# A change to a kernel

A Trainium2 kernel in raw Bass for eight cores. Each change is traced through the code before it is run; then its result is given, and at the end why.

## The inputs

From the reference program:

~~~python
kernel_name = 'mk_sandwich_d2_jaxref_1024_3e81e3'
~~~

The reference program's inputs, by name, type and shape, before any split over the cores:

~~~text
L0_attn_x: float32 [8, 4096, 1024]
L0_attn_gamma: float32 [1024]
L0_attn_w_qkv: float32 [3072, 1024]
L0_attn_w_out: float32 [1024, 1024]
L0_ffn_rhs: float32 [1024, 1024]
L1_attn_gamma: float32 [1024]
L1_attn_w_qkv: float32 [3072, 1024]
L1_attn_w_out: float32 [1024, 1024]
L1_ffn_qweights: int32 [6, 1024, 1024]
L1_ffn_scales: float32 [6, 1024, 64]
L1_ffn_biases: float32 [6, 1024]
L1_ffn_lora_a: float32 [6, 32, 1024]
L1_ffn_lora_b: float32 [6, 1024, 32]
L1_ffn_ln_gamma: float32 [3, 1024]
L1_ffn_ln_beta: float32 [3, 1024]
~~~

## The kernel

This version passes the check below. Parts that the changes do not touch are left out, as marked.

~~~python
import numpy as np
import ml_dtypes
import concourse.bass as bass
import concourse.mybir as mybir
from concourse.bass_utils import run_bass_kernel_spmd
F32 = mybir.dt.float32
BF16 = mybir.dt.bfloat16
I32 = mybir.dt.int32
AF = mybir.ActivationFunctionType
ALU = mybir.AluOpType
AX = mybir.AxisListType
BF = ml_dtypes.bfloat16
SEQ = 4096
D = 1024
NT = SEQ // 128
# ... lines 16 to 25 left out
class Prog:
# ... lines 27 to 56 left out
        self.vc = 0
# ... lines 58 to 64 left out
    def add(self, eng, fn, waits=(), inc=None, dma=False, chain=True):
# ... lines 66 to 73 left out
        for s, _ in ws:
# ... lines 75 to 79 left out
    def barrier(self):
        ws = [(s, self.c(s)) for s in self.counts if self.c(s) > 0]
        for eng in self.ENGINES:
            self.add(eng, _nop, waits=ws)
# ... lines 84 to 88 left out
                    def f(eng):
                        hw = {}
                        own = {}
                        for (e, fn, waits, incs, dma, chain) in steps:
                            if e != name:
                                continue
                            pend = []
                            if name != "tensor" and chain:
                                for (s, v) in own.items():
                                    if v > hw.get(s, 0):
                                        pend.append((s, v))
                                        hw[s] = v
                            for (s, v) in waits:
                                if v > hw.get(s, 0):
                                    pend.append((s, v))
                                    hw[s] = v
                            for (s, v) in pend[:-1]:
                                eng.wait_ge(self.sems[s], v)
                            inst = fn(eng)
                            if pend:
                                s, v = pend[-1]
                                inst._wait_ge(self.sems[s], v)
                            for (s, a) in incs:
                                inst.then_inc(self.sems[s], a)
                                if not dma:
                                    own[s] = own.get(s, 0) + a
# ... lines 115 to 131 left out
        self.epscol = A("epscol", [128, 1], F32)
        assert self.off <= nc.sbuf_top, f"SBUF over budget: {self.off}"
        self.ps2 = [nc.alloc_psum_tensor(f"pp{i}", [128, 1024], F32) for i in range(4)]
        self.pf = [self.ps2[i // 2][:, i % 2 * 512:(i % 2 + 1) * 512] for i in range(6)]
# ... lines 136 to 163 left out
    p.vc = p.c("vc")
def engine_queues(p):
    def PE(fn, *waits, inc=False):
        p.add("tensor", fn, waits=[w for w in waits if w], inc="mm" if inc else None)
        return ("mm", p.c("mm"))
    def DV(fn, *waits):
        return ("ve", p.add("vector", fn, waits=[w for w in waits if w], inc="ve"))
    def AC(fn, *waits):
        return ("ae", p.add("scalar", fn, waits=[w for w in waits if w], inc="ae", chain=False))
    def GP(fn, *waits):
        return ("ge", p.add("gpsimd", fn, waits=[w for w in waits if w], inc="ge"))
    def DMA(out, in_, sem, *waits):
        v = p.add("sync", lambda e: e.dma_start(out=out, in_=in_),
                  waits=[w for w in waits if w], inc=sem, dma=True, chain=False)
        return (sem, v)
    return PE, DV, AC, GP, DMA
def rsqrt_eps(DV, var, y, vh, t, *waits):
    DV(lambda e: e.tensor_scalar(vh, var, 1e-5, -0.5, ALU.add, ALU.mult), *waits)
    DV(lambda e: e.tensor_scalar(y.bitcast(I32), vh.bitcast(I32), -0.5, 519526879.0,
                                 ALU.mult, ALU.add))
    for _ in range(3):
        DV(lambda e: e.scalar_tensor_tensor(t, y, y, vh, ALU.mult, ALU.mult))
        tok = DV(lambda e: e.tensor_scalar(y, t, 1.5, y, ALU.add, ALU.mult))
    return tok
def quantise_rhs(p, M, S, io, free):
    rhsT, rhs, rrow, rq = io["rhsT"], io["rhs"], io["rrow"], io["rq"]
    PE, DV, AC, GP, DMA = engine_queues(p)
    rb_free = None
    for o in range(NF):
        for hf in (0, 1):
# ... lines 194 to 201 left out
    for k, c in ((0, S.rsc), (1, S.rin)):
        st = ("rr", p.add("sync", lambda e, k=k, c=c: e.dma_start(
            out=rrow[k].rearrange("(o p) -> p o", p=128), in_=c[:], allow_slow_non_contiguous=True),
            waits=[d], inc="rr", dma=True, chain=False))
# ... lines 206 to 218 left out
def fold_weights(p, M, S, io):
    qwT, scT, laN, lbT, wfold = (io[k] for k in ("qwT", "scT", "laN", "lbT", "wfold"))
    PE, DV, AC, GP, DMA = engine_queues(p)
# ... lines 222 to 228 left out
    q_free, s_free, o_free = [None] * 2, [None] * 2, [None] * 2
# ... lines 230 to 238 left out
    def dequant(n):
# ... lines 240 to 242 left out
        a = AC(lambda e: e.activation(qf, S.fqi[:, s, :], AF.Identity, bias=S.neg1[:],
                                      scale=1.0 / 7.5), d1, neg1_ok)
        s_free[s] = mul[n] = GP(lambda e: e.tensor_mul(qf, qf, S.fsc[:, s, :]), a, d2)
# ... lines 246 to 256 left out
        for hf in (0, 1):
# ... lines 258 to 273 left out
    for _ in range(4):
# ... lines 275 to 282 left out
def centre_biases(p, M, S, io, free):
    PE, DV, AC, GP, DMA = engine_queues(p)
    rb_free = None
    for i in range(3):
        for hf in (0, 1):
# ... lines 288 to 292 left out
        DV(lambda e: e.tensor_scalar(S.fws[:, 1:2], S.fws[:, 0:1], 1.0 / D, None, ALU.mult))
        DV(lambda e, i=i: e.tensor_scalar(M.bc[:, i, :], M.bcol[:, 2 * i, :], S.fws[:, 1:2], None,
                                          ALU.subtract), ("dc", p.dc))
class AttnMem:
    def __init__(self, nc, base):
# ... lines 298 to 300 left out
        def put(name, shape, dt, at=None):
            nonlocal off
            size = int(np.prod(shape[1:])) * {F32: 4, BF16: 2, I32: 4}[dt]
            o = off if at is None else at
            t = nc.alloc_sbuf_tensor_at("s_" + name, shape, dt, offset=o)
            if at is None:
                off += (size + 31) & ~31
            assert o + size <= self.end, (name, o + size, self.end)
            self.at[name] = o
            return t, o
        self.kT, okT = put("kT", [128, 8, 4096], BF16)
        self.v, ov = put("v", [128, 32, 1024], BF16)
        self.bst, _ = put("bst", [128, 2, 2, 6], F32)
        self.mv, _ = put("mv", [128, 2, 2], F32)
        self.r8, _ = put("r8", [128, 4], F32)
        self.y8, _ = put("y8", [128, 4], F32)
        self.t8, _ = put("t8", [128, 4], F32)
        self.cf, _ = put("cf", [128, 2, 2], F32)
        self.kmax, _ = put("kmax", [128, 8, 8], F32)
        self.qmax, _ = put("qmax", [128, 8, 8], F32)
        self.negM, _ = put("negM", [128, 8, 8], F32)
        self.gq, _ = put("gq", [128, 8], F32)
        self.sel, _ = put("sel", [128, 2, 128], BF16)
        self.rmx, _ = put("rmx", [128, 8], F32)
        self.rsc, _ = put("rsc", [128, 8], F32)
        self.rin, _ = put("rin", [128, 8], F32)
        self.eps, _ = put("eps", [128, 32], F32)
        self.fws, _ = put("fws", [128, 2], F32)
        self.neg1, _ = put("neg1", [128, 1], F32)
# ... lines 330 to 335 left out
        self.prep, opr = put("prep", [128, 2, 1024], BF16)
        self.sq, _ = put("sq", [128, 4, 512], BF16)
# ... lines 338 to 340 left out
        self.fqi, _ = put("fqi", [128, 2, 1024], I32, at=oxn)
        self.fqf, _ = put("fqf", [128, 2, 1024], F32, at=oxn)
        self.fsc, _ = put("fsc", [128, 2, 1024], F32, at=ox)
        self.fla, _ = put("fla", [32, 1024], BF16, at=ox + 8192)
        self.flb, _ = put("flb", [32, 1024], BF16, at=ox + 10240)
        self.fo, _ = put("fo", [128, 2, 1024], BF16, at=opr)
# ... lines 347 to 350 left out
        self.q, _ = put("q", [128, 2, 8, 512], BF16, at=oxn)
        self.feat, _ = put("feat", [128, 2, 8, 512], BF16, at=owk)
        self.probs, _ = put("probs", [128, 4, 1024], BF16, at=oq)
        self.dl, _ = put("dl", [128, 2, 1024], F32, at=oq)
        self.rb, _ = put("rb", [128, 512], F32, at=owv + 8192)
        self.ri, _ = put("ri", [128, 1024], F32, at=owv + 12288)
        self.rq, _ = put("rq", [128, 512], BF16, at=owv + 10240)
        self.y, _ = put("y", [128, 2, 1024], F32, at=opr)
        self.rcp, _ = put("rcp", [128, 2, 512], F32, at=owv)
        self.hi, _ = put("hi", [128, 512], BF16, at=owv + 4096)
        self.lo, _ = put("lo", [128, 512], BF16, at=owv + 5120)
        self.qb, _ = put("qb", [128, 1024], BF16, at=owv + 6144)
        pc = owv + 11264
        self.pst, _ = put("pst", [128, 2, 6], F32, at=pc)
        self.pmv, _ = put("pmv", [128, 2, 2], F32, at=pc + 64)
        self.pc, _ = put("pc", [128, 2, 8], F32, at=pc + 96)
def emit_attn(p, M, S, io, layer, made=None, side=None, side_A=None, q1=None, ahead=None):
    x_src, x_dst = io["x_src"], io["x_dst"]
    wqkvT, woutT, qspill = io["wqkvT"], io["woutT"], io["qspill"]
    gc = M.gcol[:, layer, :]
    PE, DV, AC, GP, DMA = engine_queues(p)
    pf = [t[:] for t in M.pf]
    DV(lambda e: e.memset(S.sel[:, 0, :], 1.0 / 32.0))
    sel_ok = DV(lambda e: e.memset(S.sel[:, 1, :], 1.0 / 128.0))
# ... lines 375 to 390 stand in the diff
            d = DV(lambda e, i=i: e.bn_aggr(S.mv[:, i, :], S.bst[:, i, :, :]))
        r8, y8, cf = S.r8, S.y8, S.cf
        AC(lambda e: e.activation(r8[:, 0:2], S.mv[:, :, 1], AF.Sqrt), d)
        a = AC(lambda e: e.activation(r8[:, 2:4], S.mv[:, :, 1], AF.Sqrt, bias=M.epscol[:]), d,
               ("vc", p.vc))
        DV(lambda e: e.reciprocal(y8[:, 0:2], r8[:, 2:4]), a)
        DV(lambda e: e.tensor_mul(r8[:, 0:2], r8[:, 0:2], y8[:, 0:2]))
        DV(lambda e: e.tensor_scalar(r8[:, 0:2], r8[:, 0:2], 32.0, 1e-12, ALU.mult, ALU.max))
        DV(lambda e: e.reciprocal(r8[:, 0:2], r8[:, 0:2]))
        DV(lambda e: e.scalar_tensor_tensor(cf[:, :, 1], r8[:, 0:2], 32.0, y8[:, 0:2], ALU.mult,
# ... lines 401 to 412 stand in the diff
        C, i, s = t // 4, t % 2, (t // 4) % 2
        for j in range(NF):
            tok = PE(lambda e, j=j, i=i: e.transpose(
                M.pb[i][:, j, :], S.prep[:, i, j * 128:(j + 1) * 128], M.ident_bf[:]),
                *((applied[t], pb_free[i], ("dc", p.dc)) if j == 0 else ()), inc=(j == NF - 1))
        prep_free[i] = tok
# ... lines 419 to 425 left out
    def load_w(m, off, tiles, *waits):
        for fi in tiles:
            w_in[m, fi] = DMA(stage(m, fi)[:], wqkvT[fi * 128:(fi + 1) * 128, off:off + D],
                              f"sw{m}{fi}", *waits)
    def cast_w(m, fi, eng):
        wb, g = ((S.wk, gc), (S.wq, S.gq), (S.wv, gc))[m]
        src = stage(m, fi)
        if eng == "v":
            tok = DV(lambda e: e.tensor_scalar(wb[:, fi, :], src[:], g[:, fi:fi + 1], None, ALU.mult),
                     w_in[m, fi], gq_ok)
        elif eng == "a":
            tok = AC(lambda e: e.activation(wb[:, fi, :], src[:], AF.Copy, scale=g[:, fi:fi + 1]),
                     w_in[m, fi], gq_ok)
        else:
            tok = GP(lambda e: e.tensor_scalar(wb[:, fi, :], src[:], g[:, fi:fi + 1], 0.0, ALU.mult,
                                               ALU.add), w_in[m, fi], gq_ok)
# ... lines 442 to 448 stand in the diff
        transposes(0)
        transposes(1)
        load_w(1, 0, range(8))
        prep_stats(2)
        transposes(2)
        transposes(3)
# ... lines 455 to 469 left out
    def load_q(qt):
        q_in[qt] = DMA(S.q[:, qt % 2, :, :], qspill[qt], f"sq{qt % 2}", q_free[qt % 2], q_store[qt])
    def load_wo(tiles, *waits):
        for fi in tiles:
            wo_in[fi] = DMA(S.wost[fi][:], woutT[fi * 128:(fi + 1) * 128, :], f"sw0{fi}", *waits)
    def centre_wo(fi, wq_free):
        for hf in (0, 1):
            DV(lambda e, hf=hf: e.bn_stats(
                S.bst[:, 0, hf, :], S.wost[fi][:, hf * 512:(hf + 1) * 512]), wo_in[fi])
        DV(lambda e: e.bn_aggr(S.mv[:, 0, :], S.bst[:, 0, :, :]))
        return DV(lambda e: e.tensor_scalar(
            S.wo[:, fi, :], S.wost[fi][:], S.mv[:, 0, 0:1], None, ALU.subtract), wq_free)
    def guards():
        for C in range(1, NQ):
            DV(lambda e, C=C: e.tensor_max(S.kmax[:, :, C], S.kmax[:, :, C], S.kmax[:, :, C - 1]))
        DV(lambda e: e.tensor_scalar(S.negM[:], S.qmax[:], -0.5 * C1, None, ALU.mult))
        return DV(lambda e: e.scalar_tensor_tensor(S.negM[:], S.kmax[:], -0.5 / C1, S.negM[:],
                                                   ALU.mult, ALU.add))
    for C in range(NQ):
# ... lines 489 to 493 left out
        def norm(i):
            nonlocal nn
            b = nn % 2
            mv = PE(lambda e, i=i, b=b: e.matmul(pf[4 + b], M.ones128[:], S.sq[:, i % 4, :],
                                                 start=True, stop=True, skip_group_check=True),
                    sq_tok[i], nrm_free[b], ("vc", p.vc), inc=True)
            sq_free[i % 4] = mv
            dst = S.kmax if i < 8 else S.qmax
            nrm_free[b] = DV(lambda e, i=i, b=b, C=C: e.reduce_max(
                dst[:, i % 8, C:C + 1], pf[4 + b], axis=AX.X), mv)
            nn += 1
        for g in range(24):
# ... lines 506 to 509 left out
            for fi in range(NF):
                if g < 16:
                    fn = lambda e, b=b, fi=fi, o=o, wb=wb, xn=xn: e.matmul(
                        pf[b], wb[:, fi, o * 128:(o + 1) * 128], xn[:, fi, :],
                        start=(fi == 0), stop=(fi == NF - 1))
                else:
                    tt, hf = o // 2, o % 2
                    fn = lambda e, b=b, fi=fi, tt=tt, hf=hf, xn=xn: e.matmul(
                        pf[b], xn[:, fi, tt * 128:(tt + 1) * 128],
# ... lines 519 to 521 left out
            if g < 8:
                ev = AC(lambda e, o=o, b=b, C=C: e.activation(
                    S.kT[:, o, C * 512:(C + 1) * 512], pf[b], AF.Copy), tok, kt_free if C == NQ - 1 else None,
                    *(cast_all if C else ()))
                sq_tok[g] = GP(lambda e, o=o, C=C: e.tensor_mul(
# ... lines 527 to 586 left out
    for _ in extra:
        pass
    if side_A:
        done = [(s, p.c(s)) for s in ("ve", "fo0", "fo1")]
        for eng in ("sync", "vector", "gpsimd"):
            p.add(eng, _nop, waits=done)
# ... lines 593 to 599 left out
    PO = [M.pb32[0][:], M.pb32[1][:]]
    st = {"rs": nrm_free[0], "misc": nrm_free[1], "hl": None}
    s_free = [(grp_free[0], grp_free[1]), (grp_free[2], grp_free[3])]
    po_free = [pb_free[0], pb_free[1]]
# ... lines 604 to 627 left out
        tok = AC(lambda e, b=b, w=w, sl=sl, h=h, qt=qt: e.activation(
            S.probs[:, sl, 0:w], PS[b][:, 0:w], AF.Exp, bias=S.negM[:, h, qt:qt + 1], scale=1.0),
            s_tok[i], negM_ok, probs_free[sl])
        s_free[b] = (tok,)
# ... lines 632 to 637 left out
    def emit_AV(i, ready):
        qt, h, pr = steps[i]
        po, sl = PO[h % 2], i % 4
# ... lines 641 to 688 left out
    xb_in, xb_free = {}, [wo_ok] * 3
    x_free_A = list(x_free)
# ... lines 691 to 695 left out
    def out_group(qt, n):
        tt, hf = n // 2, n % 2
# ... lines 698 to 706 left out
        st["misc"] = DV(lambda e: e.tensor_copy(S.y[:, ys, hf * 512:(hf + 1) * 512], MISC), y_free[ys])
        if hf == 1:
            ag = aggregate(t)
            queue(t, (4, lambda: scale_of(t, ag)), (6, lambda: residual(t, S.y[:, ys, :])))
            if q1 is not None:
                stats, root, centre, scale, integers = quantise(t, S.x[:, t % 3, :], x_done)
                queue(t, (8, stats), (10, centre), (12, root), (14, scale), (18, integers))
# ... lines 714 to 722 left out
    def aggregate(t):
        return DV(lambda e: e.bn_aggr(S.mv[:, t % 2, :], S.bst[:, t % 2, :, :]), st.get(("r", t % 2)))
    def rsqrt(out, tmp, var, tok):
        l = AC(lambda e: e.activation(tmp, var, AF.Ln, bias=M.epscol[:]), tok, ("vc", p.vc))
        return AC(lambda e: e.activation(out, tmp, AF.Exp, scale=-0.5), l)
    def scale_of(t, ag):
        i = t % 2
        st["r", i] = rsqrt(S.y8[:, i:i + 1], S.t8[:, i:i + 1], S.mv[:, i, 1:2], ag)
    def residual(t, src):
        i, b = t % 2, t % 3
        st["x", i] = r = DV(lambda e: e.scalar_tensor_tensor(
            S.x[:, b, :], src, S.y8[:, i:i + 1], S.x[:, b, :], ALU.mult, ALU.add), xb_in[t],
            st["r", i])
        xb_free[b] = x_done[t] = DMA(x_dst[t * 128:(t + 1) * 128, :], S.x[:, b, :], f"so{b}", r)
        if q1 is None and t + 3 < NT:
            load_xb(t + 3)
    def quantise(t, d, d_free):
# ... lines 740 to 742 left out
        xs = S.x[:, b, :]
        def stats():
            for hf in (0, 1):
                DV(lambda e, hf=hf: e.bn_stats(S.pst[:, hf, :], xs[:, hf * 512:(hf + 1) * 512]))
            st["a", i] = DV(lambda e: e.bn_aggr(S.pmv[:, i, :], S.pst[:]), st.get(("s", i)))
        def root():
            st["s", i] = rsqrt(c[1], c[2], var, st["a", i])
        def centre():
            DV(lambda e: e.tensor_scalar(d, xs, mean, None, ALU.subtract), d_free.get(t))
            DV(lambda e: e.tensor_reduce(c[0], d, AX.X, ALU.max, apply_absolute_value=True))
        def scale():
            DV(lambda e: e.tensor_scalar(c[3], c[0], c[1], 1e-12, ALU.mult, ALU.max), st["s", i])
            DV(lambda e: e.reciprocal(c[4], c[3]))
            DV(lambda e: e.scalar_tensor_tensor(c[5], c[4], 127.0, c[1], ALU.mult, ALU.mult))
            DV(lambda e: e.scalar_tensor_tensor(S.eps[:, t:t + 1], c[4], 127.0 * 127.0 * 1e-5, c[4],
                                                ALU.mult, ALU.mult))
            st["t", i] = DV(lambda e: e.tensor_scalar(d, d, c[5], MAGIC, ALU.mult, ALU.add))
        def integers():
            if 12 <= t < NT - 4:
                a = DV(lambda e: e.tensor_scalar(S.qb[:], d, -MAGIC, None, ALU.add), q_done.get(t - 1))
            else:
                a = AC(lambda e: e.activation(S.qb[:], d, AF.Copy, bias=-MAGIC), st["t", i],
                       q_done.get(t - 1), wo_ok)
            st["n", i] = xb_free[b] = a
            x_free_A[b] = x_done[t]
            q_done[t] = DMA(q1[t], S.qb[:], "qb", a)
            if t + 3 < NT:
                load_xb(t + 3)
        return stats, root, centre, scale, integers
    def last_tiles():
        qt, rest = NQ - 1, None
        for tt in range(4):
            t, P = qt * 4 + tt, M.ps2[tt % 2]
            for hf in (0, 1):
                for fi in range(NF):
                    tok = PE(lambda e, fi=fi, tt=tt, hf=hf, P=P: e.matmul(
                        P[:, hf * 512:(hf + 1) * 512], S.feat[:, qt % 2, fi, tt * 128:(tt + 1) * 128],
                        S.wo[:, fi, hf * 512:(hf + 1) * 512], start=(fi == 0), stop=(fi == NF - 1),
                        skip_group_check=True),
                        *((st["feat", qt], *s_free[tt % 2], wo_ok) if fi == 0 else ()),
                        inc=(fi == NF - 1))
                DV(lambda e, hf=hf, P=P, tt=tt: e.bn_stats(S.bst[:, tt % 2, hf, :],
                                                           P[:, hf * 512:(hf + 1) * 512]), tok)
            scale_of(t, aggregate(t))
            if rest:
                for f in rest:
# ... lines 789 to 794 stand in the diff
                root()
        if rest:
            for f in rest:
                f()
    N = len(steps)
    more = side(p, M, S, io, (A_mm, wo_ok)) if side else iter(())
    emit_S(0)
# ... lines 802 to 806 left out
    for i in range(N):
# ... lines 808 to 817 left out
        if pr % 2 == 1:
            rs = emit_RS(i, [ready[i - 1], ready[i]])
        while todo and todo[0][0] <= i:
            todo.pop(0)[1]()
        if pr == 2 * qt + 1:
            totals, divide = head_end(qt, h, av, rs)
# ... lines 824 to 827 left out
        if ahead and qt == NQ - 1 and h == 6 and pr == 0:
            for _ in more:
                pass
            ahead.send(last_S[qt - 1])
        run_later(i)
        if out_q and i >= next_out and st["misc"] and may_start(*out_q[0]):
            per = max(1, (2 * qt + 2) * H // 9)
            assert out_q[0][0] == qt - 1
            out_group(*out_q.pop(0))
            next_out = (next_out if next_out > i - per else i) + per
    for _, f in todo:
        f()
    assert not out_q
    run_later(now + 18)
# ... lines 842 to 848 stand in the diff
        def put(name, shape, dt, at):
            return nc.alloc_sbuf_tensor_at("m_" + name, shape, dt, offset=at)
        k = S.at["kT"]
        self.x = put("x", [128, 10, 1024], F32, k)
        self.y = put("y", [128, 2, 1024], F32, k + 49152)
        self.rs = put("rs", [128, 1024], F32, k + 57344)
# ... lines 855 to 867 left out
        self.cf, self.nb = col("cf", [128, 2]), col("nb", [128, 2])
# ... lines 869 to 872 left out
        self.qT = put("qT", [128, 2, 8, 128], BF16, S.at["sq"])
def emit_mid(p, M, S, Z, io):
    x_src, x_dst, wqkvT = io["x_src"], io["x_dst"], io["wqkvT"]
    PE, DV, AC, GP, DMA = engine_queues(p)
    ident = M.ident_bf[:]
    TRQ = M.pb
    TRX = [b.bitcast(BF16).rearrange("p (a b) -> p a b", b=128) for b in M.pf[4:6]]
    NB = NT // 2
    x_in, q_tok, qT_tok, y_tok, x2_tok, xn_tok, rdy = {}, {}, {}, {}, {}, {}, {}
    def X(t):
        return Z.x[:, t % 10, :]
    def load_x(t):
        x_in[t] = DMA(X(t), x_src[t * 128:(t + 1) * 128, :], f"mx{t % 10}", F["x"][t % 10],
                      F["xs"][t % 10], hand["x"][t])
    def load_q(t):
        q_tok[t] = DMA(Z.q[:, t % 4, :], io["q1"][t], f"mq{t % 4}", F["q"][t % 4],
                        hand["q"][t])
    free = yield
    w_ok = [DMA(Z.w[:, 0:4, :], io["rq"][0:4].rearrange("j p o -> p j o"), "mw0", free,
                ("rq", p.c("rq")))]
    hand = yield
    F = {"x": [hand["S"]] * 10, "xs": [None] * 10, "q": [hand["AV"]] * 4}
    for t in range(4):
        load_q(t)
    w_ok.append(DMA(Z.w[:, 4:8, :], io["rq"][4:8].rearrange("j p o -> p j o"), "mw1", hand["S"]))
# ... lines 898 to 907 stand in the diff
    w_in = {}
    def load_w(n):
        m, fi = wlist[n]
        off = (D, 0, 2 * D)[m]
        w_in[n] = DMA(S.x[:, n % 3, :], wqkvT[fi * 128:(fi + 1) * 128, off:off + D], f"sx{n % 3}",
                      *F["st"][n % 3])
    def cast_w(n):
        m, fi = wlist[n]
        wb, g = ((S.wk, gc), (S.wq, S.gq[:]), (S.wv, gc))[m]
        F["st"][n % 3] = (GP(lambda e: e.tensor_scalar(
            wb[:, fi, :], S.x[:, n % 3, :], g[:, fi:fi + 1], 0.0, ALU.mult, ALU.add),
            w_in[n], gq_ok, *(after["all"] if n == 0 else ())),)
        if n + 3 < 24:
            load_w(n + 3)
    def Q(t):
        i = t % 2
        for j in range(NF):
            tok = PE(lambda e, j=j: e.transpose(TRQ[i][:, j, :], Z.q[:, t % 4, j * 128:(j + 1) * 128],
                                                ident),
                     *((q_tok[t], F["trq"][i], ("dc", p.dc)) if j == 0 else ()), inc=(j == NF - 1))
        F["q"][t % 4] = tok
        if t + 4 < NT:
            load_q(t + 4)
        if t < 2:
            ev = AC(lambda e: e.activation(Z.qT[:, i, :, :], TRQ[i], AF.Copy), tok)
# ... lines 933 to 938 stand in the diff
        for hf in (0, 1):
            for j in range(NF):
                tok = PE(lambda e, j=j, hf=hf: e.matmul(
                    M.ps2[i][:, hf * 512:(hf + 1) * 512], Z.qT[:, i, j, :],
                    Z.w[:, j, hf * 512:(hf + 1) * 512], start=(j == 0), stop=(j == NF - 1)),
                    *((qT_tok[t], *w_ok, F["ps"][i]) if j == 0 else ()), inc=(j == NF - 1))
        F["qT"][i] = g_tok[t] = tok
    def Y(t):
        i = t % 2
        y = F["ps"][i] = DV(lambda e: e.scalar_tensor_tensor(
            Z.y[:, i, :], M.ps2[i][:], 1.0, Z.rs[:], ALU.mult, ALU.mult,
            accum_out=Z.sum[:, 0, i:i + 1]), g_tok[t], rs_ok, F["y"][i])
        y_tok[t] = rdy["jk"] = AC(lambda e: e.activation(
            Z.junk[:], Z.y[:, i, :], AF.Square, accum_out=Z.ssq[:, i:i + 1]), y, rdy.get("e1"),
            rdy.get("jk"))
    def E1(n):
        DV(lambda e: e.tensor_scalar(Z.m1[:], Z.sum[:, 0, :], 1.0 / D, None, ALU.mult))
        DV(lambda e: e.tensor_mul(Z.v1[:], Z.m1[:], Z.m1[:]))
        DV(lambda e: e.scalar_tensor_tensor(Z.v1[:], Z.ssq[:], 1.0 / D, Z.v1[:], ALU.mult,
                                            ALU.subtract), y_tok[2 * n + 1])
        d = rdy["e1"] = DV(lambda e: e.tensor_add(Z.v1[:], Z.v1[:], S.eps[:, 2 * n:2 * n + 2]))
        rdy["s1"] = AC(lambda e: e.activation(Z.s1[:], Z.v1[:], AF.Sqrt), d)
    def E2(n):
        DV(lambda e: e.reciprocal(Z.r1[:], Z.s1[:]), rdy["s1"], rdy.get("z"))
        d = DV(lambda e: e.scalar_tensor_tensor(Z.nb1[:], Z.m1[:], -1.0, Z.r1[:], ALU.mult, ALU.mult))
        for i in (0, 1):
            t = 2 * n + i
            a = rdy["z"] = AC(lambda e, i=i: e.activation(
                Z.y[:, i, :], Z.y[:, i, :], AF.Identity, bias=Z.nb1[:, i:i + 1],
                scale=Z.r1[:, i:i + 1]), d)
            x2_tok[t] = F["y"][i] = GP(lambda e, t=t, i=i: e.tensor_add(X(t), X(t), Z.y[:, i, :]),
                                       a, x_in[t])
            F["xs"][t % 10] = DMA(x_dst[t * 128:(t + 1) * 128, :], X(t), f"mo{t % 10}", x2_tok[t])
    def L1(n):
        for i in (0, 1):
            t = 2 * n + i
            for hf in (0, 1):
                DV(lambda e, t=t, hf=hf: e.bn_stats(Z.bs2[:, hf, :], X(t)[:, hf * 512:hf * 512 + 512]),
                   x2_tok[t])
            d = DV(lambda e, i=i: e.bn_aggr(Z.mv2[:, i, :], Z.bs2[:]), rdy.get("sv"))
        AC(lambda e: e.activation(Z.sv[:], Z.mv2[:, :, 1], AF.Sqrt), d, rdy.get("l1"))
        rdy["sv"] = AC(lambda e: e.activation(Z.sve[:], Z.mv2[:, :, 1], AF.Sqrt, bias=M.epscol[:]))
    def L2(n):
        DV(lambda e: e.reciprocal(Z.sve[:], Z.sve[:]), rdy["sv"])
        DV(lambda e: e.tensor_mul(Z.l2[:], Z.sv[:], Z.sve[:]))
        rdy["l1"] = DV(lambda e: e.tensor_scalar(Z.l2[:], Z.l2[:], 32.0, 1e-12, ALU.mult, ALU.max))
        DV(lambda e: e.reciprocal(Z.l2[:], Z.l2[:]))
        DV(lambda e: e.scalar_tensor_tensor(Z.cf[:], Z.l2[:], 32.0, Z.sve[:], ALU.mult, ALU.mult),
           rdy.get("xn"))
        d = rdy["l1"] = DV(lambda e: e.scalar_tensor_tensor(Z.nb[:], Z.mv2[:, :, 0], -1.0, Z.cf[:],
                                                            ALU.mult, ALU.mult))
        for i in (0, 1):
            t = 2 * n + i
            xn_tok[t] = F["x"][t % 10] = rdy["xn"] = AC(lambda e, t=t, i=i: e.activation(
                S.prep[:, i, :], X(t), AF.Identity, bias=Z.nb[:, i:i + 1], scale=Z.cf[:, i:i + 1]),
                d, F["prep"][i])
            if t + 10 < NT:
                load_x(t + 10)
    def T(t):
        i = t % 2
        for j in range(NF):
            tok = PE(lambda e, j=j: e.transpose(TRX[i][:, j, :], S.prep[:, i, j * 128:(j + 1) * 128],
                                                ident),
                     *((xn_tok[t], F["trx"][i], ("dc", p.dc)) if j == 0 else ()), inc=(j == NF - 1))
        F["prep"][i] = tok
        F["trx"][i] = AC(lambda e: e.activation(
            Z.xn[t // 4][:, :, t % 4 * 128:(t % 4 + 1) * 128], TRX[i], AF.Copy), tok,
            g_tok[NT - 1] if t // 4 == NQ - 1 else None)
    for n in range(3):
        load_w(n)
    nw = 0
    for g in range(NB + 2):
# ... lines 1011 to 1017 stand in the diff
            E2(e)
        if g < NB:
            G(2 * g)
            G(2 * g + 1)
        if 0 <= l < NB:
            L1(l)
            L2(l)
        if g < NB:
            Y(2 * g)
            Y(2 * g + 1)
        if 0 <= l < NB:
            T(2 * l)
            T(2 * l + 1)
        for _ in range(2):
# ... lines 1032 to 1034 left out
    yield
class FfnMem:
    def __init__(self, nc, base):
        off = (base + 31) & ~31
        end = nc.sbuf_top
        def put(name, shape, dt, at=None):
            nonlocal off
            size = int(np.prod(shape[1:])) * {F32: 4, BF16: 2, I32: 4}[dt]
            o = off if at is None else at
            t = nc.alloc_sbuf_tensor_at("f_" + name, shape, dt, offset=o)
            if at is None:
                off += (size + 31) & ~31
            assert o + size <= end, (name, o + size, end)
            return t, o
# ... lines 1049 to 1051 left out
        self.xp, _ = put("xp", [128, 2, 1024], F32)
        self.prep, _ = put("prep", [128, 4, 1024], BF16)
        self.r, _ = put("r", [128, 2, 512], F32)
        self.u, _ = put("u", [128, 2, 512], BF16)
        self.sq, _ = put("sq", [128, 5, 512], BF16)
        self.yf, oyf = put("yf", [128, 2, 1024], F32)
        self.xf, _ = put("xf", [128, 2, 1024], F32)
        self.b5f, _ = put("b5f", [64, 1024], F32, at=oyf)
        self.b5, _ = put("b5", [64, 1024], BF16)
        self.s32, _ = put("s32", [64, 128], BF16)
# ... lines 1062 to 1067 stand in the diff
def emit_f1(p, M, F, io):
    wfold, brow, x_src, x_dst = io["wfold"], io["brow"], io["x_src"], io["x_dst"]
    PE, DV, AC, GP, DMA = engine_queues(p)
    pf = M.pf
    ident = M.ident_bf[:]
    ST, TR = M.pb32[1], M.pb[0]
# ... lines 1074 to 1080 stand in the diff
    xp_in, xf_in, stats, prepped = {}, {}, {}, {}
    def load_xp(t):
        b = t % 2
        xp_in[t] = DMA(F.xp[:, b, :], x_src[t * 128:(t + 1) * 128, :], f"fx{b}", S["xp_free"][b])
    def pro_stats(t):
        b, k = t % 2, t % 4
        xs, cf = F.xp[:, b, :], F.cf[:, b, :]
        for hf in (0, 1):
            DV(lambda e, hf=hf: e.bn_stats(F.bsp[:, hf, :], xs[:, hf * 512:(hf + 1) * 512]),
               xp_in[t])
        DV(lambda e: e.bn_aggr(F.mp[:], F.bsp[:]))
        rsqrt_eps(DV, F.mp[:, 1:2], cf[:, 0:1], cf[:, 2:3], cf[:, 3:4], prepped.get(t - 2))
        stats[t] = DV(lambda e: e.scalar_tensor_tensor(cf[:, 1:2], F.mp[:, 0:1], -1.0, cf[:, 0:1],
                                                       ALU.mult, ALU.mult))
    def pro_apply(t):
        b, k = t % 2, t % 4
        xs, cf = F.xp[:, b, :], F.cf[:, b, :]
        prepped[t] = S["xp_free"][b] = AC(lambda e: e.activation(
            F.prep[:, k, :], xs, AF.Identity, bias=cf[:, 1:2], scale=cf[:, 0:1]), stats[t],
            S["prep_free"][k])
        if t + 2 < NT:
            load_xp(t + 2)
    def pro_transpose(t):
        g, k = t // 4, t % 4
        for j in range(NF):
            tok = PE(lambda e, j=j: e.transpose(TR[:, j, :], F.prep[:, k, j * 128:(j + 1) * 128],
# ... lines 1107 to 1111 left out
        h_ready[g] = S["tr_free"] = AC(lambda e: e.activation(
# ... lines 1113 to 1118 left out
    def stat(oc, sq):
        k, s = sq
        t = PE(lambda e: e.matmul(ST, M.ones128[:], F.sq[:, k, :], start=(oc == 0),
                                  stop=(oc == NF - 1), skip_group_check=True),
               s, *((S["st_free"], ("vc", p.vc)) if oc == 0 else ()), inc=True)
        S["sq_free"][k] = t
        return t
    def Y1(g, blk, hook):
        i, hb, yb = 2 * blk, h_buf[g], g % 4
        sqt = []
        for oc in range(NF):
            b = bank()
            for j in range(NF):
                tok = PE(lambda e, j=j, oc=oc, b=b: e.matmul(
                    pf[b], F.w[i][:, j, oc * 128:(oc + 1) * 128], F.h[hb][:, j, :],
                    start=(j == 0), stop=(j == NF - 1)),
                    *((h_ready[g], w_ready[i], S["m_free"][b]) if j == 0 else ()),
                    inc=(j == NF - 1))
            ev = S["m_free"][b] = AC(lambda e, oc=oc, b=b: e.activation(
                F.yg[yb][:, oc, :], pf[b], AF.Identity, bias=M.bc[:, blk, oc:oc + 1]),
# ... lines 1139 to 1141 left out
            sqt.append((k, GP(lambda e, oc=oc, k=k: e.tensor_mul(
# ... lines 1143 to 1148 left out
        rs = F.r[:, k, :]
        def norm():
            for o in range(NF - 3, NF):
                t = stat(o, sqt[o])
            S["st_free"] = a = AC(lambda e: e.activation(
                rs, ST, AF.Sqrt, bias=M.epscol[:], scale=1.0 / D), t, S["r_free"][k], ("vc", p.vc))
            DV(lambda e: e.reciprocal(rs, rs), a)
        def act(ocs):
            for oc in ocs:
                n = S["nu"] % 2
                S["nu"] += 1
                d = DV(lambda e, oc=oc, n=n: e.tensor_mul(F.u[:, n, :], F.yg[yb][:, oc, :], rs),
                       S["u_free"][n])
                g_ready[g] = S["u_free"][n] = AC(lambda e, oc=oc, n=n: e.activation(
                    F.yg[yb][:, oc, :], F.u[:, n, :], AF.Gelu, bias=M.lbcol[:, blk, oc:oc + 1],
                    scale=M.lgcol[:, blk, oc:oc + 1]), d, ("dc", p.dc))
# ... lines 1165 to 1167 left out
    def Y2(g, blk, hook):
        i, hb, yb = 2 * blk + 1, h_buf[g], g % 4
        for oc in range(NF):
            b = bank()
            for j in range(NF):
                tok = PE(lambda e, j=j, oc=oc, b=b: e.matmul(
                    pf[b], F.w[i][:, j, oc * 128:(oc + 1) * 128], F.yg[yb][:, j, :],
                    start=(j == 0), stop=(j == NF - 1)),
                    *((g_ready[g], w_ready[i], S["m_free"][b]) if j == 0 else ()),
                    inc=(j == NF - 1))
            S["m_free"][b] = DV(lambda e, oc=oc, b=b: e.scalar_tensor_tensor(
                F.h[hb][:, oc, :], pf[b], M.bcol[:, i, oc:oc + 1], F.h[hb][:, oc, :],
                ALU.add, ALU.add), tok, h_used[g], ("dc", p.dc))
            hook(oc)
        h_ready[g] = S["m_free"][b]
        S["yg_free"][yb] = tok
# ... lines 1184 to 1189 stand in the diff
            t, k = g * 4 + tt, tt % 2
            cols = slice(tt * 128, (tt + 1) * 128)
            bs = []
            for hf in (0, 1):
                b = bank()
                bs.append(b)
                for j in range(NF):
                    PE(lambda e, j=j, b=b, hf=hf: e.matmul(
                        pf[b], F.yg[yb][:, j, cols], F.w[5][:, j, hf * 512:(hf + 1) * 512],
                        start=(j == 0), stop=False, skip_group_check=True),
                        *((g_ready[g], w_ready[5], S["m_free"][b], h_ready[g]) if j == 0 else ()))
                PE(lambda e, b=b, hf=hf: e.matmul(
                    pf[b], F.s32[:], F.b5[:, hf * 512:(hf + 1) * 512], start=False, stop=False,
                    skip_group_check=True), b5_ok)
                for c in range(4):
                    tok = PE(lambda e, c=c, b=b, hf=hf: e.matmul(
                        pf[b][:, c * 128:(c + 1) * 128], F.h[hb][:, hf * 4 + c, cols], ident,
# ... lines 1207 to 1228 stand in the diff
            tok = tile(tt)
        S["yg_free"][yb] = tok
        S["h_free"][hb] = tok
    load_xp(0)
    load_xp(1)
    def load_w(i):
        w_ready[i] = DMA(F.w[i][:], wfold[i], f"fw{i}")
    load_w(0)
    DV(lambda e: e.memset(F.s32[:], 1.0 / 32.0))
    plan = {u: {oc: [] for oc in range(NF)} for u in range(48)}
# ... lines 1239 to 1252 left out
    b5_in = DMA(F.b5f[:], brow[5:6, :].broadcast_to([64, D]), "fb5")
# ... lines 1254 to 1260 left out
    b5_ok = DV(lambda e: e.tensor_sub(F.b5[32:64, :], F.b5f[32:64, :], F.b5[32:64, :]))
    load_xf(0)
    load_xf(1)
# ... lines 1264 to 1268 left out
    for u, (kind, g, blk) in enumerate(units):
        def hook(oc, u=u):
            for fn in plan[u][oc]:
                fn()
        if kind == 1:
            for oc, fns in Y1(g, blk, hook).items():
                plan[u + 1][oc] = fns + plan[u + 1][oc]
        elif blk < 2:
# ... lines 1277 to 1282 stand in the diff
    p.probs_gate_g = [None, None]
    M = Mem(nc)
    return nc, p, M
def _finish(p):
    p.add("sync", _nop, waits=[(s, p.c(s)) for s in ("do0", "do1")])
    p.emit()
def build_fused_program():
    nc, p, M = _new_prog()
    S = AttnMem(nc, M.off)
# ... lines 1292 to 1303 left out
    brow = nc.dram_tensor("brow", [6, D], F32, kind="ExternalInput").ap()
# ... lines 1305 to 1308 left out
    q1 = nc.dram_tensor("q1", [NT, 128, D], BF16, kind="Internal").ap()
    wfold = nc.dram_tensor("wfold", [6, 128, 8, D], BF16, kind="Internal").ap()
# ... lines 1311 to 1317 left out
    io = dict(base, x_src=x, x_dst=xbuf, wqkvT=wqkvT0, woutT=woutT0, rhsT=rhsT, rhs=rhs)
    Z = MidMem(nc, S)
    mid = emit_mid(p, M, S, Z, dict(base, x_src=xbuf, x_dst=xbuf, wqkvT=wqkvT1))
    next(mid)
    mid.send(emit_attn(p, M, S, io, 0, side=quantise_rhs, q1=q1, ahead=mid))
    p.barrier()
    io = dict(base, x_src=xbuf, x_dst=xbuf, wqkvT=wqkvT1, woutT=woutT1, qwT=qwT, scT=scT,
              laN=laN, lbT=lbT, brow=brow, wfold=wfold)
    emit_attn(p, M, S, io, 1, Z.xn, side_A=fold_weights, side=centre_biases)
    p.barrier()
    io = dict(base, x_src=xbuf, x_dst=out, brow=brow, wfold=wfold)
# ... lines 1329 to 1352 left out
def kernel(**inputs):
    ins = {k: np.asarray(v) for k, v in inputs.items()}
    w = _layout_weights(ins)
    xs = [np.ascontiguousarray(ins["L0_attn_x"][b]) for b in range(8)]
    cores = list(range(8))
    nc = build_fused_program()
    in_maps = [dict(w, x=xs[b]) for b in range(8)]
    res = run_bass_kernel_spmd(nc, in_maps, core_ids=cores)
    return np.stack([res.results[b]["out"] for b in range(8)], axis=0)
~~~

## The check

Each version is built for the chip and then run in the instruction-level simulator with its race detector on. The run must end, and the outputs must be finite and agree with the reference within bounds. A version can fail by a data race, a semaphore race, a deadlock, NaN or inf, wrong values, a read of memory that it has not written, or a refusal by the build. The simulator fills memory that was never written with NaN and refuses most reads of bytes that still belong to an earlier tile. The race detector takes semaphore waits and drains, with what follows from them, as order. Queue order serves between TensorE's matmuls and transposes, except in the row-tile case below; on another engine it does not order a compute instruction's write after an earlier compute instruction's read, whatever the distance. It also counts as data races, when nothing orders them, two engines on one PSUM bank and 32-partition quadrant, reads included; two matmuls from different row tiles of one tiling mode into one bank and quadrant; and two Pool instructions in which different Q7 cores both read or both write the same 16 partitions, the cores being counted from each operand's start partition. A wait on an engine's compute instruction covers its earlier compute instructions. Most reads of SBUF or PSUM bytes last written under another tensor's name are refused, padding included.

## Change 1, to the kernel above

~~~diff
--- before.py
+++ after.py
@@ -375,16 +375,18 @@
     gq_ok = DV(lambda e: e.tensor_scalar(S.gq[:], gc, SCALE_ATTN, None, ALU.mult), ("dc", p.dc))
     x_free = [None, None, None]
     x_in = {}
+    def X(t):
+        return S.dl[:, 0, :] if t == 3 else S.x[:, t % 3, :]
     def load_x(t):
         b = t % 3
-        x_in[t] = DMA(S.x[:, b, :], x_src[t * 128:(t + 1) * 128, :], f"sx{b}", x_free[b])
+        x_in[t] = DMA(X(t), x_src[t * 128:(t + 1) * 128, :], f"sx{b}", x_free[b])
     prep_free = [None, None]
     pb_free = [None, None]
     xnT_free = [None, None]
     applied = {}
     def prep_stats(t0):
         for i in (0, 1):
-            xs = S.x[:, (t0 + i) % 3, :]
+            xs = X(t0 + i)
             for hf in (0, 1):
                 DV(lambda e, xs=xs, i=i, hf=hf: e.bn_stats(
                     S.bst[:, i, hf, :], xs[:, hf * 512:(hf + 1) * 512]), x_in[t0 + i])
@@ -401,12 +403,12 @@
                                             ALU.mult))
         for i in (0, 1):
             t, b = t0 + i, (t0 + i) % 3
-            tok = DV(lambda e, i=i, b=b: e.tensor_scalar(
-                S.prep[:, i, :], S.x[:, b, :], S.mv[:, i, 0:1], cf[:, i, 1:2],
+            tok = DV(lambda e, i=i, t=t: e.tensor_scalar(
+                S.prep[:, i, :], X(t), S.mv[:, i, 0:1], cf[:, i, 1:2],
                 ALU.subtract, ALU.mult), prep_free[i])
             x_free[b] = tok
             applied[t] = tok
-            if t + 3 < NT:
+            if 0 < t < NT - 3:
                 load_x(t + 3)
     xn_ready = {}
     def transposes(t):
@@ -442,7 +444,7 @@
         w_ok[m][tok[0]] = tok[1]
     w_ok = [{}, {}, {}]
     if made is None:
-        for t in range(3):
+        for t in range(4):
             load_x(t)
         load_w(0, D, range(8))
         prep_stats(0)
@@ -789,6 +791,8 @@
                     f()
             residual(t, P[:])
             s_free[tt % 2] = (st["x", t % 2],)
+            if ahead and tt == 1:
+                ahead.send(po_free)
             if q1 is not None:
                 stats, root, *rest = quantise(t, S.dl[:, tt % 2, :], {t: st.get(("n", t % 2))})
                 stats()
@@ -842,7 +846,7 @@
     if ahead:
         ahead.send({"S": last_S[NQ - 1], "AV": av, "x": x_done, "q": q_done})
     last_tiles()
-    return {"xb": [(xb_free[b], x_free_A[b]) for b in range(3)], "ps": [s_free[0][0], s_free[1][0]], "po": po_free, "rs": st["rs"],
+    return {"xb": [(xb_free[b], x_free_A[b]) for b in range(3)], "ps": [s_free[0][0], s_free[1][0]], "rs": st["rs"],
             "misc": st["misc"], "all": [(n, p.c(n)) for n in ("mm", "ve", "ae", "qb", "rq") if p.c(n)]}
 class MidMem:
     def __init__(self, nc, S):
@@ -898,10 +902,6 @@
     rs_ok = DMA(Z.rs[:], io["rrow"][0:1, :].broadcast_to([128, D]), "mr", hand["S"], ("rr", p.c("rr")))
     for t in range(10):
         load_x(t)
-    after = yield
-    F.update({"y": [None] * 2, "qT": [None] * 2, "trq": list(after["po"]),
-              "trx": [after["rs"], after["misc"]], "ps": list(after["ps"]), "prep": [None] * 2,
-              "st": list(after["xb"])})
     gc = M.gcol[:, 1, :]
     gq_ok = DV(lambda e: e.tensor_scalar(S.gq[:], gc, SCALE_ATTN, None, ALU.mult), ("dc", p.dc))
     wlist = [(m, fi) for m in range(3) for fi in range(NF)]
@@ -933,6 +933,12 @@
         else:
             ev = DV(lambda e: e.tensor_copy(Z.qT[:, i, :, :], TRQ[i]), tok, F["qT"][i])
         qT_tok[t] = F["trq"][i] = ev
+    F.update({"qT": [None] * 2, "trq": list((yield))})
+    for t in range(2):
+        Q(t)
+    after = yield
+    F.update({"y": [None] * 2, "trx": [after["rs"], after["misc"]], "ps": list(after["ps"]), "prep": [None] * 2,
+              "st": list(after["xb"])})
     g_tok = {}
     def G(t):
         i = t % 2
@@ -1011,7 +1017,7 @@
         e, l = g - 1, g - 2
         if 0 <= e < NB:
             E1(e)
-        if g < NB:
+        if 0 < g < NB:
             Q(2 * g)
             Q(2 * g + 1)
         if 0 <= e < NB:
@@ -1062,6 +1068,7 @@
         self.bst, _ = put("bst", [128, 2, 6], F32)
         self.bsp, _ = put("bsp", [128, 2, 6], F32)
         self.mv, _ = put("mv", [128, 2], F32)
+        self.mvf, _ = put("mvf", [128, 2, 2], F32)
         self.mp, _ = put("mp", [128, 2], F32)
         self.cf, _ = put("cf", [128, 2, 4], F32)
         self.rr, _ = put("rr", [128, 2, 4], F32)
@@ -1074,7 +1081,7 @@
     S = {"h_free": [None] * 6, "prep_free": [None] * 4, "xp_free": [None] * 2, "tr_free": None,
          "m_free": [None] * 6, "nm": 0, "nsq": 0, "nu": 0,
          "yg_free": [None] * 4, "sq_free": [None] * 5, "st_free": None, "r_free": [None] * 2,
-         "u_free": [None] * 2, "yf_free": [None] * 2, "xf_free": [None] * 2}
+         "finish": None, "root": [None] * 2, "rr_free": [None] * 2, "u_free": [None] * 2, "yf_free": [None] * 2, "xf_free": [None] * 2}
     h_buf = {g: g for g in range(6)}
     h_buf.update({6: 0, 7: 1})
     h_ready, h_used, g_ready, w_ready = {}, {}, {}, {}
@@ -1184,6 +1191,10 @@
     def load_xf(t):
         b = t % 2
         xf_in[t] = DMA(F.xf[:, b, :], x_src[t * 128:(t + 1) * 128, :], f"fr{b}", S["xf_free"][b])
+    def finish():
+        f, S["finish"] = S["finish"], None
+        if f:
+            f()
     def Y2_last(g, hook):
         hb, yb = h_buf[g], g % 4
         def tile(tt):
@@ -1207,22 +1218,28 @@
                         start=False, stop=(c == 3), skip_group_check=True), inc=(c == 3))
                 DV(lambda e, b=b, hf=hf: e.bn_stats(F.bst[:, hf, :], pf[b]), tok)
                 if hf == 0:
+                    finish()
                     hook(2 * tt)
-            rr = F.rr[:, k, :]
-            DV(lambda e: e.bn_aggr(F.mv[:], F.bst[:]))
-            rsqrt_eps(DV, F.mv[:, 1:2], rr[:, 0:1], rr[:, 2:3], rr[:, 3:4], S["yf_free"][k])
-            d = DV(lambda e: e.scalar_tensor_tensor(rr[:, 1:2], F.mv[:, 0:1], -1.0, rr[:, 0:1],
-                                                    ALU.mult, ALU.mult))
-            for hf, b in enumerate(bs):
-                a = S["m_free"][b] = AC(lambda e, b=b, hf=hf: e.activation(
-                    F.yf[:, k, hf * 512:(hf + 1) * 512], pf[b], AF.Identity, bias=rr[:, 1:2],
-                    scale=rr[:, 0:1]), d, S["yf_free"][k], b5_ok)
-            xb = t % 2
-            o = S["yf_free"][k] = GP(lambda e: e.tensor_add(
-                F.xf[:, xb, :], F.xf[:, xb, :], F.yf[:, k, :]), a, xf_in[t])
-            S["xf_free"][xb] = DMA(x_dst[t * 128:(t + 1) * 128, :], F.xf[:, xb, :], f"do{xb}", o)
-            if t + 2 < NT:
-                load_xf(t + 2)
+            rr, xs = F.rr[:, k, :], F.xf[:, k, :]
+            d = DV(lambda e: e.bn_aggr(F.mvf[:, k, :], F.bst[:]), S["root"][k])
+            S["root"][k] = r = AC(lambda e: e.activation(
+                rr[:, 2:3], F.mvf[:, k, 1:2], AF.Sqrt, bias=M.epscol[:]), d, S["rr_free"][k],
+                ("vc", p.vc))
+            def residual():
+                DV(lambda e: e.reciprocal(rr[:, 0:1], rr[:, 2:3]), r)
+                d = DV(lambda e: e.scalar_tensor_tensor(rr[:, 1:2], F.mvf[:, k, 0:1], -1.0, rr[:, 0:1],
+                                                        ALU.mult, ALU.mult), S["yf_free"][k])
+                a = AC(lambda e: e.activation(F.yf[:, k, :], xs, AF.Identity, bias=rr[:, 1:2]), d,
+                       xf_in[t], S["yf_free"][k], b5_ok)
+                for hf, b in enumerate(bs):
+                    o = S["m_free"][b] = DV(lambda e, b=b, hf=hf: e.scalar_tensor_tensor(
+                        F.yf[:, k, hf * 512:(hf + 1) * 512], pf[b], rr[:, 0:1],
+                        F.yf[:, k, hf * 512:(hf + 1) * 512], ALU.mult, ALU.add), a)
+                S["rr_free"][k], S["xf_free"][k] = o, a
+                S["yf_free"][k] = DMA(x_dst[t * 128:(t + 1) * 128, :], F.yf[:, k, :], f"do{k}", o)
+                if t + 2 < NT:
+                    load_xf(t + 2)
+            S["finish"] = residual
             hook(2 * tt + 1)
             return tok
         for tt in range(4):
@@ -1277,6 +1294,7 @@
             Y2(g, blk, hook)
         else:
             Y2_last(g, hook)
+    finish()
 def _new_prog():
     nc = bass.Bass("TRN2", target_bir_lowering=False, dynamic_dma_scratch_size=512)
     p = Prog(nc)
~~~

### Trace

1. The hunks in order.
 - Attention prologue: new `X(t)` sends tile 3 to `S.dl[:, 0, :]`. `load_x`, `prep_stats` and the apply step use it. The reload guard becomes `0 < t < NT - 3`. Semaphore `sx{t % 3}` is unchanged.
 - Layer 0 start: `range(3)` becomes `range(4)`.
 - `last_tiles`: `ahead.send(po_free)` at tt == 1, and `"po"` leaves the returned dict.
 - `emit_mid`: `gq_ok` and `wlist` are emitted earlier. A new yield takes `po_free`, then Q(0) and Q(1) run. The loop skips Q at g = 0.
 - FFN: new `mvf`, `root`, `rr_free`, `finish`. The last residual of a tile is deferred. The normalised sum is built in `F.yf`, evacuated from `pf[b]` by VectorE, and stored from `F.yf` on `do{k}`.
 - `emit_f1` ends with `finish()`.

2. Prologue loads by hand, layer 0, `made is None`. `x_free = [None, None, None]`, and nothing sets it before the loop.
 - t=0: b=0, destination `S.x[:, 0, :]`, `sx0` +16, so `x_in[0]` is (sx0, 16).
 - t=1 uses `sx1`. t=2 uses `sx2`.
 - t=3: b = 3 % 3 = 0, destination `S.dl[:, 0, :]`, `sx0` +16, wait `x_free[0]` = None, so `x_in[3]` is (sx0, 32).

 In the old code load 3 came from `prep_stats(0)` after `x_free[0] = tok`. That put it behind the apply of tile 0, which itself comes after the wait for 16.

3. Question: does anything order the second `sx0` DMA after the wait for the first? `DMA` adds with `chain=False`, so the sync queue adds no wait of its own, and the only wait passed is None. All four DMAs are issued back to back. The Trainium skill's DMA page says DMAs through one engine or queue are not ordered in completion, and that two in-flight DMAs sharing a semaphore can satisfy the earlier wait from the later one's increments. The first `bn_stats` waits `x_in[0]`, that is sx0 >= 16. A mix of both DMAs' engine increments can meet it while `S.x[:, 0, :]` has not fully landed. No printed line closes this. It happens at the very start of the run, on two plain unconditional loads.

4. Does a later wait rescue it? `prep_stats(2)` waits sx0 >= 32, which is the total and therefore sound for tile 3. It comes after the tile-0 wait and does not protect that one. The distinct destination `S.dl` removes the buffer conflict but leaves the shared counter.

5. Reloads after that. In `prep_stats(0)`, t=0 skips and t=1 loads tile 4 into slot 1. In `prep_stats(2)`, t=2 loads 5 into slot 2 and t=3 loads 6 into slot 0, after `x_free[0]` = apply of tile 3. VectorE's chain makes that follow the apply of tile 0. No tile is loaded twice and none is missed.

6. `S.dl` lies at `oq`, shared with `probs`. What `oq` holds in the prologue is in left-out lines, so the overlap of tile 3 with it stays undecided. The read under the name `s_dl` follows a write under that name.

7. Generator handshakes. `next`, `send(last_S)`, `send({...})`, `send(po_free)` and the final `mid.send` match the yields one to one, and the last `yield` receives the end. F gets `qT` and `trq` before Q(0), and `y`, `trx`, `ps` and `st` before the loop. The loop's `0 < g` prevents a second Q(0) and Q(1).

8. Early Q. It transposes into `M.pb`, guarded by `po_free`, whose list is the `po_free` of the heads. `last_tiles` itself works in `M.ps2[0]` and `[1]`, so the PE streams use different tensors. Q(0) waits `q_tok[0]`, a load gated on `hand["q"][0]`. The evacuation is ScalarE into `Z.qT` after `tok`. `load_q(4)` and `load_q(5)` wait `hand["q"]` of those tiles, already filled in. No conflict follows from printed lines.

9. FFN tail operands. Sqrt on ScalarE with a pointer bias, and a VectorE `scalar_tensor_tensor` with one PSUM input and one SBUF input, are legal. `mvf` slot k is rewritten only after `S["root"][k]`. `yf` is first written after `b5_ok`, so the `b5f` alias is covered. The store from `yf` sets `yf_free[k]`, which the next ScalarE write waits on. The input `xf` is released by `a`, its only reader.

10. Question: is the deferred release of banks safe? In `Y2_last`, `S["m_free"][b]` is now set only in `residual`, run by `finish()`. That runs at the next `Y2_last` tile with hf == 0, or at the very end.
 - Within a group, tile 1's first half takes another of six banks and then `finish()` runs, so tile 0's two banks are released in time.
 - After tile 3 of a group, `residual` stays pending across any unit that is not `Y2_last`.
 - `h_buf` maps groups 6 and 7 onto buffers 0 and 1, so some `Y1` and `Y2` units must follow an earlier `Y2_last`.
 - `Y1` takes eight banks in turn and waits the stale `m_free[b]` for tile 3's banks. The PE can then overwrite `pf[b]` before the VectorE residual reads it.

 The unit order and `bank` are in left-out lines, but the buffer reuse makes such a unit necessary. This is a second fault, in PSUM, in the FFN phase.

11. Weighing. The tile-0 and tile-3 loads share `sx0` with no order, in the first instructions of layer 0, on every schedule. The PSUM fault arises far later, in the FFN phase. The forecast is that the check meets the semaphore race first: a wait for sx0 >= 16 that two unordered increments can satisfy.

Verdict before the run: it fails with a semaphore race (chance of passing: 4 in 100).

### Result

The version failed with a semaphore race.

~~~text
SemaphoreRace: DVE (I-1093) waits for semaphore $103 sx0 >= 16, which can be met by SP (I-199) (incremented it to 16) and also by SP (I-202) (incremented it to 32): on hardware the wait may pass after either.
~~~

## Trying a fix

Step 3 found it: SP (I-199) loads tile 0, SP (I-202) tile 3, both on `sx0`, unordered for DVE (I-1093). Load 3 needs `x_in[0]` first; that keeps early prefetch and counts. Step 10's stale `m_free` also needs `finish()` before a unit that reuses the banks.

~~~diff
--- before.py
+++ after.py
@@ -380,5 +380,5 @@
     def load_x(t):
         b = t % 3
-        x_in[t] = DMA(X(t), x_src[t * 128:(t + 1) * 128, :], f"sx{b}", x_free[b])
+        x_in[t] = DMA(X(t), x_src[t * 128:(t + 1) * 128, :], f"sx{b}", x_free[b] or x_in.get(t - 3))
     prep_free = [None, None]
     pb_free = [None, None]
@@ -1285,4 +1285,6 @@
                 units += [(kind, batch * 4 + g, blk) for kind in (1, 2) for g in part]
     for u, (kind, g, blk) in enumerate(units):
+        if kind == 1 or blk < 2:
+            finish()
         def hook(oc, u=u):
             for fn in plan[u][oc]:
~~~

Tile 3's load now starts after `sx0` reaches 16, so its increment follows those counted by the first wait; totals stay 16 and 32. The pending residual sets `m_free` before `Y1` or `Y2` takes a bank, while tiles inside a group stay deferred. No semaphore or memory is added. The main risk is a left-out write into the bytes of `S.dl` while tile 3 is still read. Chance of passing: 66 in 100.

The patched version passed the check.

The pass confirms that the wait on `x_in[0]` closes the `sx0` race; the patched version was not run on a chip. This is a cure that keeps the spare buffer. It gives up overlap: the sync queue issues tile 3 and the loads behind it only once tile 0 has landed. The `finish()` hunk was not tested alone, and its need rests on step 10's reading of left-out `bank` and unit order.

## Why change 1 failed

With DMA increments of 16 on one semaphore, an increment that a wait did not count is safe only if it is ordered after that wait or after the increments that the wait counted. Before the change `x_free[0] = tok` gave the first order, behind the apply of tile 0. The Trainium skill's DMA page makes the lack of both a chip hazard: engines finish independently, so a chip could read a stale `S.x[:, 0, :]`.

The trace in hindsight. Steps 2 and 3 decided it and hold.

Step 10's second fault was neither confirmed nor refuted: the failing run reported only the semaphore race, and the patched version adds `finish()` before each `Y1` or `Y2` unit, so its pass does not show whether the stale `m_free` would have failed. Step 6 rested on the left-out `oq` lines. The patched version still loads tile 3 into `S.dl`, and its pass suggests that the overlap is ordered there. Step 8 also leaned on the unprinted placement of `M.pb`.

To carry over. When a change issues another DMA earlier into a spare buffer, check its semaphore as well as its destination: unless the later increment is ordered after the earlier DMA's wait, or after the increments which that wait counts, that wait can be met by either.
